# A change to a kernel

A Trainium2 kernel in raw Bass. Each change is traced through the code before it is run; then its result is given, and at the end why.

## The inputs

From the reference program:

~~~python
kernel_name = 'mk_seq_postln_d1_jaxref_r8_73ab13'
~~~

The reference program's inputs, by name, type and shape:

~~~text
L0_attn_x: float32 [2, 1024, 256]
L0_attn_qkv: float32 [256, 768]
L0_attn_o_proj: float32 [256, 256]
L0_attn_gamma: float32 [256]
L0_attn_beta: float32 [256]
L0_ffn_wq: float32 [256, 2048]
L0_ffn_bq: float32 [2048]
L0_ffn_wk: float32 [256, 2048]
L0_ffn_bk: float32 [2048]
L0_ffn_wv: float32 [256, 2048]
L0_ffn_bv: float32 [2048]
L0_ffn_wo: float32 [2048, 256]
L0_ffn_bo: float32 [256]
L0_ffn_ln1_w: float32 [256]
L0_ffn_ln1_b: float32 [256]
L0_ffn_ln2_w: float32 [256]
L0_ffn_ln2_b: float32 [256]
L0_ffn_w_gate: float32 [256, 4]
L0_ffn_we1: float32 [4, 256, 256]
L0_ffn_be1: float32 [4, 256]
L0_ffn_we2: float32 [4, 256, 256]
L0_ffn_be2: float32 [4, 256]
~~~

## The kernel

This version passes the check below. Parts that the changes do not touch are left out, as marked.

~~~python
from contextlib import ExitStack
import numpy as np
import concourse.bass as bass
from concourse import mybir
F32 = mybir.dt.float32
F32R = mybir.dt.float32r
BF16 = mybir.dt.bfloat16
ALU = mybir.AluOpType
ACT = mybir.ActivationFunctionType
AX = mybir.AxisListType
P = 128
BATCH, T, D = 2, 1024, 256
NT = T // P
KD = D // P
HEADS, HD = 16, 128
# ... lines 16 to 18 left out
CH = 512
NC = T // CH
TC = CH // P
MASKED = -1e30
S1_SCALE = 1.0 / 16.0
HEAD_SCALE = float(1.0 / np.sqrt(HD))
THETA = 10000.0
SECTIONS = ("S1", "PRO", "BODY", "LAST", "POST")
TG0 = [0, 1, 2, 3, 4, 6, 8, 10]
TG = [[i + 1] if i < 4 else [4, i - 3] for i in range(NT)]
NTG = 12
KEYS = [[(0, 256)], [(0, 256)], [(0, 384)], [(0, 512)],
# ... lines 31 to 39 stand in the diff
def _attention_uses(h, fills, ends):
    pv = lambda c: [("pv", x, c) for x in ((0, 1) if h is None else (h,))]
    wo = lambda c: [("wo", h, c, g) for g in range(2)]
    uses = []
    for i in range(NT):
        if i == TC:
            uses += pv(0)
        if i == TC + 1:
# ... lines 48 to 63 stand in the diff
class Count:
    def __init__(self, sem, s1=0, pro=0, body=0, last=0, post=0, step=1, lead=0):
        self.sem, self.body, self.step, self.lead = sem, body, step, lead
        n = dict(zip(SECTIONS, (s1, pro, body * (PAIRS - 1), last, post)))
        self.first = {s: sum(n[x] for x in SECTIONS[:k]) for k, s in enumerate(SECTIONS)}
        self.batch = sum(n.values())
    def at(self, w, n):
        passed = self.lead + self.first[w.section] + n + 1
        assert passed > 0
        return w.base(self.batch * self.step, self.body * self.step) + passed * self.step
class Where:
    def __init__(self, eng, b, section, it=0):
        self.eng, self.b, self.section, self.it, self.known = eng, b, section, it, {}
    def base(self, batch, turn):
        if (batch, turn) not in self.known:
            turns = self.it * turn if self.section == "BODY" else 0
            self.known[batch, turn] = self.eng.snap(self.b * batch + turns)
        return self.known[batch, turn]
    def place(self, use):
        return SHARED[self.section].index(use)
def build(nc, A):
    with ExitStack() as ctx:
# ... lines 86 to 109 left out
        stage = sb("stage", [P, NT, D])
        rows = sb("rows", [P, NT, D])
        acc = sb("acc", [P, NT, D])
# ... lines 113 to 119 left out
        v_hi = sb("v_hi", [P, NT, D], F32R)
# ... lines 121 to 164 left out
        x_ld = counted("x_ld", s1=2, step=16)
# ... lines 166 to 181 left out
        v_w = counted("v_w", lead=1, s1=1, pro=1, body=1)
# ... lines 183 to 186 left out
        s1_lo = counted("s1_lo", s1=8)
        qb_done = counted("qb_done", pro=6, body=8, last=2)
# ... lines 189 to 196 left out
        qk_lo_done = counted("qk_lo_done", pro=6, body=8, last=2)
        def slot_of(w, n):
            return (QK_SLOT0[w.section] + n) % QK_SLOTS
        def group_of(w, n):
            return QK["BODY" if n < 0 else w.section][n]
# ... lines 202 to 205 left out
        v_staged = counted("v_staged", s1=4, pro=4, body=4)
        v_hi_done = [counted("vA_hi", s1=2, pro=2, body=2), counted("vB_hi", s1=2, body=2, last=2)]
# ... lines 208 to 240 left out
        def _(sp):
            w_attn = A["L0_attn_qkv"]
            def first_loads():
                for dst, src in ((cos_t[:, :], A["rope_cos"]), (sin_t[:, :], A["rope_sin"])):
                    sp.dma_start(dst, src).then_inc(const_ld, 16)
                with nc.allow_non_contiguous_dma(reason="a few short vectors, once"):
                    for m, name in enumerate(("attn_gamma", "ffn_ln1_w", "ffn_ln2_w")):
                        sp.dma_start(ln_w[:, m, :], A["L0_" + name].rearrange("(k p) -> p k", p=P)).then_inc(const_ld, 16)
                    for m, name in enumerate(("attn_beta", "ffn_ln1_b", "ffn_ln2_b")):
                        sp.dma_start(ln_b[:, m, :], A["L0_" + name].rearrange("(k p) -> p k", p=P)).then_inc(const_ld, 16)
                    sp.dma_start(be1[:, :, :].rearrange("p e i -> p (e i)"),
                                 A["L0_ffn_be1"].rearrange("e (i p) -> p (e i)", p=P)).then_inc(const_ld, 16)
                    sp.dma_start(w_gate[:, :, :], A["L0_ffn_w_gate"].rearrange("(k p) e -> p k e", p=P)).then_inc(const_ld, 16)
                    sp.dma_start(bo[:, 0, :], A["L0_ffn_bo"].partition_broadcast(P)).then_inc(const_ld, 16)
            def at(offset):
                return offset if isinstance(offset, int) else sp.snap(offset)
            def load_qk(w, h, head):
                cols = bass.ds(at(head * HD), HD)
                sp.wait_ge(qk_w[h].sem, qk_w[h].at(w, -1))
                sp.dma_start(wqk_st[:, h, 0], A["L0_ffn_wq"][:, cols].rearrange("(k p) n -> p k n", p=P)).then_inc(qk_ld[h].sem, 16)
                sp.dma_start(wqk_st[:, h, 1], A["L0_ffn_wk"][:, cols].rearrange("(k p) n -> p k n", p=P)).then_inc(qk_ld[h].sem, 16)
                sp.dma_start(bqk_st[:, h, 0:1], A["L0_ffn_bq"][cols].unsqueeze(1)).then_inc(qk_ld[h].sem, 16)
                sp.dma_start(bqk_st[:, h, 1:2], A["L0_ffn_bk"][cols].unsqueeze(1)).then_inc(qk_ld[h].sem, 16)
            def load_v(w, pair):
                cols = bass.ds(at(pair * 2 * HD), 2 * HD)
                sp.wait_ge(v_staged.sem, v_staged.at(w, -1))
                sp.dma_start(wv_st[:, :, :], A["L0_ffn_wv"][:, cols].rearrange("(k p) n -> p k n", p=P)).then_inc(v_ld.sem, 16)
                sp.dma_start(bv[:, 0, :], A["L0_ffn_bv"][cols].partition_broadcast(P)).then_inc(v_ld.sem, 16)
            def load_wo(w, h, head):
                rows_ = bass.ds(at(head * HD), HD)
                sp.wait_ge(wo_w[h].sem, wo_w[h].at(w, -1))
                sp.dma_start(wo_st[:, h, :], A["L0_ffn_wo"][rows_, :]).then_inc(wo_ld[h].sem, 16)
            def swap(w, n):
                sp.wait_ge(qb_done.sem, qb_done.at(w, n))
                x = slot_of(w, n)
                half = HD // 2
                sp.dma_start(qs[0:half, x, :], qb[half:HD, x, :]).then_inc(swapped[x].sem, 16)
                sp.dma_start(qs[half:HD, x, :], qb[0:half, x, :]).then_inc(swapped[x].sem, 16)
            first_loads()
            sp.sem_inc(stored.sem, 16)
            with sp.Fori(0, BATCH) as b:
# ... lines 282 to 285 left out
                sp.dma_start(stage[:, :, :], x_rows).then_inc(x_ld.sem, 16)
                for h in range(2):
                    sp.wait_ge(qk_w[h].sem, qk_w[h].at(w, -1))
                    for j in range(2):
                        cols = slice(j * D + h * HD, j * D + (h + 1) * HD)
                        sp.dma_start(wqk_st[:, h, j], w_attn[:, cols].rearrange("(k p) n -> p k n", p=P)).then_inc(qk_ld[h].sem, 16)
                sp.wait_ge(v_w.sem, v_w.at(w, -1))
                sp.dma_start(wv_st[:, :, :], w_attn[:, 2 * D:3 * D].rearrange("(k p) n -> p k n", p=P)).then_inc(v_ld.sem, 16)
                for h in range(2):
                    sp.wait_ge(wo_w[h].sem, wo_w[h].at(w, -1))
                    sp.dma_start(wo_st[:, h, :], A["L0_attn_o_proj"][h * P:(h + 1) * P, :]).then_inc(wo_ld[h].sem, 16)
                sp.wait_ge(v_split[1].sem, v_split[1].at(w, 1))
                sp.dma_start(stage[:, :, :], x_rows).then_inc(x_ld.sem, 16)
# ... lines 299 to 321 left out
                sp.dma_start(stage[:, :, :].rearrange("p (e k) n -> p e k n", k=KD),
                             A["L0_ffn_we1"].rearrange("e (k p) n -> p e k n", p=P)).then_inc(we_ld.sem, 16)
                w = Where(sp, b, "POST")
                sp.wait_ge(we_lo.sem, we_lo.at(w, -1))
                sp.dma_start(stage[:, :, :].rearrange("p (e k) n -> p e k n", k=KD),
                             A["L0_ffn_we2"].rearrange("e (k p) n -> p e k n", p=P)).then_inc(we_ld.sem, 16)
                sp.wait_ge(rope_done.sem, rope_done.at(w, -1))
                sp.dma_start(be2[:, :, :], A["L0_ffn_be2"].partition_broadcast(P)).then_inc(be2_ld.sem, 16)
# ... lines 330 to 334 left out
        def _(pool):
# ... lines 336 to 363 left out
            def low_v_weights(w):
                pool.wait_ge(v_w_hi.sem, v_w_hi.at(w, 0))
                flat = "p k n -> p (k n)"
                pool.tensor_tensor(wv_lo[:, :, :].rearrange(flat), wv_st[:, :, :].rearrange(flat),
                                   wv_hi[:, :, :].rearrange(flat).bitcast(F32), ALU.subtract).then_inc(v_w.sem, 1)
            def low_wo(w, h):
                pool.wait_ge(wo_w_hi[h].sem, wo_w_hi[h].at(w, 0))
                pool.tensor_tensor(wo_lo[:, h], wo_st[:, h], wo_hi[:, h].bitcast(F32), ALU.subtract).then_inc(wo_w[h].sem, 1)
            def low_values(w, h):
                for c in range(NC):
                    pool.wait_ge(v_hi_done[h].sem, v_hi_done[h].at(w, c))
                    tiles, cols = slice(TC * c, TC * (c + 1)), slice(h * HD, (h + 1) * HD)
                    pool.tensor_tensor(v_lo[:, tiles, cols], stage[:, tiles, cols], v_hi[:, tiles, cols].bitcast(F32),
                                       ALU.subtract).then_inc(v_split[h].sem, 1)
# ... lines 378 to 384 stand in the diff
                h, g = group_of(w, n)
                pool.wait_ge(qk_hi_done.sem, qk_hi_done.at(w, n))
                hi, lo = ((q_hi, q_lo), (k_hi, k_lo))[g // 2]
# ... lines 388 to 399 stand in the diff
                hi = (q_hi, k_hi)[n]
                pool.tensor_tensor(lo[:, :, :].rearrange("p h n -> p (h n)"), stage[:, :, :].rearrange("p t n -> p (t n)"),
                                   hi[:, :, :].rearrange("p h n -> p (h n)").bitcast(F32),
                                   ALU.subtract).then_inc(we_lo.sem, 1)
            for count in (*qk_w, v_w, *wo_w, we_lo):
                pool.sem_inc(count.sem, count.lead)
            with pool.Fori(0, BATCH) as b:
                w = Where(pool, b, "S1")
# ... lines 408 to 410 left out
                low_v_weights(w)
                low_wo(w, 0)
                low_wo(w, 1)
                low_values(w, 0)
                low_values(w, 1)
                w = Where(pool, b, "PRO")
                scale_biases(w, 0, 3)
                low_qk_weights(w, 0)
                low_v_weights(w)
                scale_biases(w, 1, 3)
                low_qk_weights(w, 1)
# ... lines 422 to 460 stand in the diff
                low_expert(w, 1)
                for n in range(16):
                    pool.wait_ge(mid_hi.sem, mid_hi.at(w, n))
# ... lines 464 to 467 left out
        def _(act):
# ... lines 469 to 480 left out
            def add_bias(w, n):
                h, g = group_of(w, n)
                act.wait_ge(qk_mm.sem, qk_mm.at(w, n))
                if w.section != "PRO" or n >= QK_SLOTS:
                    act.wait_ge(qk_lo_done.sem, qk_lo_done.at(w, n - QK_SLOTS))
                j = g // 2
                act.activation(qb[:, slot_of(w, n), :], ps_m[:, w.place(("qk", h, g)) % 2, :], ACT.Identity,
                               bias=bqk[:, h, j:j + 1], scale=(HEAD_SCALE, 1.0)[j]).then_inc(qb_done.sem, 1)
            def high_qk(w, n):
                h, g = group_of(w, n)
                act.wait_ge(rope_done.sem, rope_done.at(w, n))
                hi = (q_hi, k_hi)[g // 2]
                act.activation(hi[:, h, g % 2 * CH:(g % 2 + 1) * CH], qb[:, slot_of(w, n), :],
                               ACT.Copy).then_inc(qk_hi_done.sem, 1)
            def high_qk_weights(w, h, last_dma, use):
                act.wait_ge(qk_ld[h].sem, qk_ld[h].at(w, last_dma))
                act.wait_ge(qk_mm.sem, qk_mm.at(w, use))
                flat = "p j k n -> p (j k n)"
                act.activation(wqk_hi[:, h].rearrange(flat), wqk_st[:, h].rearrange(flat),
                               ACT.Copy).then_inc(qk_w_hi[h].sem, 1)
            def high_v_weights(w, last_dma):
                act.wait_ge(v_ld.sem, v_ld.at(w, last_dma))
                act.wait_ge(v_mm.sem, v_mm.at(w, -1))
                flat = "p k n -> p (k n)"
                act.activation(wv_hi[:, :, :].rearrange(flat), wv_st[:, :, :].rearrange(flat),
                               ACT.Copy).then_inc(v_w_hi.sem, 1)
            def high_wo(w, h, use):
# ... lines 508 to 519 stand in the diff
                    act.wait_ge(t_mm.sem, t_mm.at(w, (n - i) // 8 * NTG + TG0[i - 1] - 1))
                elif w.section != "S1":
                    act.wait_ge(t_mm.sem, t_mm.at(w, (n - i) // 8 * NTG - (1 if i else 3)))
# ... lines 523 to 525 left out
            def high_p(w, t0, i):
                for j, size in enumerate(TG[i]):
                    n = t0 + TG0[i] + j
                    act.wait_ge(t_mm.sem, t_mm.at(w, n))
                    first = 4 * j + (4 if i < 4 else 0)
                    act.activation(pT_hi[:, first:first + size, i % 4 * P:(i % 4 + 1) * P],
                                   ps_t[:, n % 2, 0:size * P].rearrange("p (j q) -> p j q", q=P),
                                   ACT.Copy).then_inc(t_hi.sem, 1)
# ... lines 534 to 540 stand in the diff
                    elif ahead:
                        exponent(w, n0 + NT, 0, 1 - a)
                    if i == TC:
                        for j, (h, use) in enumerate(outs):
                            high_o(w, pv0 + j, h, ("pv", use, 0))
                    high_p(w, t0, i)
                    for other in others.get(i, ()):
# ... lines 548 to 553 stand in the diff
                    add_bias(w, n)
            def high_expert(w, n):
                act.wait_ge(we_ld.sem, we_ld.at(w, 0))
# ... lines 557 to 559 left out
                act.activation(hi[:, :, :].rearrange("p h n -> p (h n)"), stage[:, :, :].rearrange("p t n -> p (t n)"),
                               ACT.Copy).then_inc(we_hi.sem, 1)
            with act.Fori(0, BATCH) as b:
                w = Where(act, b, "S1")
                high_qk_weights(w, 0, 1, -1)
                high_qk_weights(w, 1, 1, -1)
                high_v_weights(w, 0)
                high_wo(w, 0, -1)
                high_wo(w, 1, -1)
# ... lines 569 to 620 stand in the diff
                act.wait_ge(gate_in.sem, gate_in.at(w, 0))
                act.activation(prob4[:, :, :], logit[:, :, :], ACT.Exp).then_inc(gate_exp.sem, 1)
                act.wait_ge(gate_in.sem, gate_in.at(w, 1))
# ... lines 624 to 632 left out
        def _(dve):
# ... lines 634 to 660 left out
            def low_qk_s1(w, n):
                dve.wait_ge(s1_hi.sem, s1_hi.at(w, n))
                hi, lo = ((q_hi, q_lo), (k_hi, k_lo))[n % 4 // 2]
                cols = slice(n % 2 * CH, (n % 2 + 1) * CH)
                dve.scalar_tensor_tensor(lo[:, n // 4, cols], ps_m[:, n % 2, :], S1_SCALE if n % 4 < 2 else 1.0,
                                         hi[:, n // 4, cols].bitcast(F32), ALU.mult,
                                         ALU.subtract).then_inc(s1_lo.sem, 1)
            def stage_values(w, g):
                dve.wait_ge(v_mm.sem, v_mm.at(w, g))
                src = ps_m[:, w.place(("v", g)) % 2, :].rearrange("p (t n) -> p t n", n=D)
                dst = stage[:, 2 * g:2 * g + 2, :]
                if w.section == "S1":
                    dve.tensor_copy(dst, src).then_inc(v_staged.sem, 1)
# ... lines 674 to 680 stand in the diff
                dve.wait_ge(cos_done.sem, cos_done.at(w, n))
                dve.tensor_tensor(qb[:, x, :], qb[:, x, :], qs[:, x, :], ALU.add).then_inc(rope_done.sem, 1)
            def row_max(w, n, i, a):
                dve.wait_ge(s_mm.sem, s_mm.at(w, n))
                k = (i + 1) * P
                dve.tensor_reduce(nmax[:, a, i:i + 1], ps_s[:, :, :].rearrange("p a n -> p (a n)")[:, i % 2 * T:i % 2 * T + k],
                                  AX.X, ALU.max, negate=True).then_inc(max_done.sem, 1)
            def low_p(w, t0, i):
                for j, size in enumerate(TG[i]):
                    n = t0 + TG0[i] + j
                    dve.wait_ge(t_hi.sem, t_hi.at(w, n))
                    first = 4 * j + (4 if i < 4 else 0)
                    part = (slice(None), slice(first, first + size), slice(i % 4 * P, (i % 4 + 1) * P))
                    dve.tensor_tensor(pT_lo[part], ps_t[:, n % 2, 0:size * P].rearrange("p (j q) -> p j q", q=P),
                                      pT_hi[part].bitcast(F32), ALU.subtract).then_inc(t_lo.sem, 1)
            def low_o(w, n, h, use):
                dve.wait_ge(o_hi.sem, o_hi.at(w, n))
                dve.tensor_tensor(oT_lo[:, h, :], ps_m[:, w.place(use) % 2, :], oT_hi[:, h, :].bitcast(F32),
                                  ALU.subtract).then_inc(o_lo.sem, 1)
            def accumulate(w, a, c, wo0, r0, use, base):
# ... lines 701 to 706 stand in the diff
                    if w.section != "S1":
                        dve.wait_ge(acc_done.sem, acc_done.at(w, n - 4))
                    for t in range(2):
                        tile = TC * c + 2 * g + t
                        last = dve.scalar_tensor_tensor(
                            acc[:, tile, :], ps_m[:, w.place(("wo", use, c, g)) % 2, t * D:(t + 1) * D],
                            rinv[:, a, tile:tile + 1], base[:, tile, :], ALU.mult, ALU.add)
                    last.then_inc(acc_done.sem, 1)
            def attention(w, a, n0, t0, pv0, wo0, r0, outs, use, ropes, values, base, ahead):
                for i in range(NT):
                    if i + 2 < NT:
                        row_max(w, n0 + i + 2, i + 2, a)
                    elif ahead:
                        row_max(w, n0 + i + 2, i + 2 - NT, 1 - a)
                    if i == TC:
                        for j, h in enumerate(outs):
                            low_o(w, pv0 + j, h, ("pv", h, 0))
                    if i == TC + 1:
                        accumulate(w, a, 0, wo0, r0, use, base)
                    low_p(w, t0, i)
                    if i in ropes:
                        rotate(w, ropes[i])
                    if i in values:
                        if values[i] == 0:
                            dve.wait_ge(v_split[1].sem, v_split[1].at(w, 1))
                        stage_values(w, values[i])
                for j, h in enumerate(outs):
                    low_o(w, pv0 + len(outs) + j, h, ("pv", h, 1))
                accumulate(w, a, 1, wo0, r0, use, base)
# ... lines 736 to 777 left out
            def mix(w, u):
                c, e = u // EXPERTS, u % EXPERTS
                for g in range(2):
# ... lines 781 to 784 left out
                    for t in range(2):
                        tile = TC * c + 2 * g + t
                        last = dve.scalar_tensor_tensor(acc[:, tile, :], ps_s[:, n % 4, t * D:(t + 1) * D],
                                                        comb[:, tile, e:e + 1], acc[:, tile, :], ALU.mult, ALU.add)
                    last.then_inc(mixed.sem, 1)
                dve.wait_ge(mixed.sem, mixed.at(w, 2 * u + 1))
                for t in range(TC):
                    tile = TC * c + t
                    last = dve.scalar_tensor_tensor(acc[:, tile, :], be2[:, e, :], comb[:, tile, e:e + 1],
                                                    acc[:, tile, :], ALU.mult, ALU.add)
                last.then_inc(bias2.sem, 1)
            with dve.Fori(0, BATCH) as b:
                w = Where(dve, b, "S1")
                dve.wait_ge(x_ld.sem, x_ld.at(w, 0))
                dve.wait_ge(stored.sem, stored.at(w, -1))
                norm(w, 0, stage, rows)
# ... lines 801 to 811 stand in the diff
                dve.tensor_tensor(acc[:, :, :], acc[:, :, :], stage[:, :, :], ALU.add).then_inc(added.sem, 1)
                dve.wait_ge(added.sem, added.at(w, 0))
                norm(w, 0, acc, x1)
                dve.wait_ge(norm_rows.sem, norm_rows.at(w, 7))
# ... lines 816 to 836 stand in the diff
                norm(w, 0, acc, rows)
                split_norm(w)
                dve.wait_ge(gate_mm.sem, gate_mm.at(w, 0))
                gating(w)
                dve.tensor_tensor(acc[:, :, :], acc[:, :, :], x1[:, :, :], ALU.add).then_inc(added.sem, 1)
# ... lines 842 to 851 left out
                norm(w, 1, acc, rows)
        @block.tensor
        def _(pe):
            pe.wait_ge(const_done, 3)
            pe.wait_ge(const_ld, 16 * SETUP_DMAS)
            def product(out, lhs, rhs, first, last):
                for k, (x, y) in enumerate(((0, 0), (0, 1), (1, 0))):
                    ins = pe.matmul(out, lhs[x], rhs[y], start=first and k == 0, stop=last and k == 2)
                return ins
            def norm_transpose(w, first_row):
                for u in range(4):
                    c, k = u // 2, u % 2
                    pe.wait_ge(norm_rows.sem, norm_rows.at(w, first_row + TC * (c + 1) - 1))
                    for t in range(TC):
                        last = pe.transpose(ps_s[:, u, t * P:(t + 1) * P], rows[:, TC * c + t, k * P:(k + 1) * P], ident[:, :])
                    last.then_inc(norm_T.sem, 1)
            def shared_bank(w, use):
                n = w.place(use)
                if n >= 2:
# ... lines 871 to 876 stand in the diff
                kind = SHARED[section][n][0]
                before = sum(u[0] == kind for u in SHARED[section][:n])
                if kind == "qk":
                    return (s1_lo if section == "S1" else qb_done), before
                return {"v": v_staged, "pv": o_lo, "wo": acc_done, "mid": gelu_done}[kind], before
            def project_qk(w, n):
                h, g = group_of(w, n)
                out = shared_bank(w, ("qk", h, g))
# ... lines 885 to 890 left out
            def project_v(w, g):
                out = shared_bank(w, ("v", g))
                for t in range(2):
                    rows_ = slice((2 * g + t) * P, (2 * g + t + 1) * P)
                    for k in range(KD):
                        last = product(out[:, t * D:(t + 1) * D], (hT_hi[:, k, rows_], hT_lo[:, k, rows_]),
                                       (wv_hi[:, k, :], wv_lo[:, k, :]), k == 0, k == KD - 1)
                last.then_inc(v_mm.sem, 1)
            def scores(w, n, i, halves):
                if w.section != "S1" or i >= 2:
                    pe.wait_ge(exp_done.sem, exp_done.at(w, n - 2))
                tile = slice(i * P, (i + 1) * P)
                for piece, (k0, width) in enumerate(KEYS[i]):
                    bank = ps_s[:, i % 2 * 2 + piece, :]
                    diagonal = k0 <= i * P < k0 + width
                    for m, h in enumerate(halves):
                        last = product(bank[:, 0:width], (q_hi[:, h, tile], q_lo[:, h, tile]),
                                       (k_hi[:, h, k0:k0 + width], k_lo[:, h, k0:k0 + width]),
                                       m == 0, m == len(halves) - 1 and not diagonal)
                    if diagonal:
                        last = pe.matmul(bank[:, i * P - k0:(i + 1) * P - k0], ident_bf[:, :], mask_bf[:, :],
                                         start=False, stop=True)
                last.then_inc(s_mm.sem, 1)
# ... lines 914 to 924 left out
            def outputs(w, c, h, t0):
                out = shared_bank(w, ("pv", h, c))
                pe.wait_ge(t_lo.sem, t_lo.at(w, t0 + (3, NTG - 1)[c]))
                tiles = TC * (c + 1)
                for j in range(tiles):
                    off = min(max(0, j - TC * c), 2) * P
                    slot = j + (4 if c == 0 else 0)
                    vals = slice(h * HD, (h + 1) * HD)
                    last = product(out[:, off:CH], (v_hi[:, j, vals], v_lo[:, j, vals]),
                                   (pT_hi[:, slot, off:CH], pT_lo[:, slot, off:CH]), j == 0, j == tiles - 1)
                last.then_inc(pv_mm.sem, 1)
            def out_project(w, c, halves, use, pv):
                for g in range(2):
                    out = shared_bank(w, ("wo", use, c, g))
                    if g == 0:
                        pe.wait_ge(o_lo.sem, o_lo.at(w, pv))
                    for t in range(2):
                        tile = slice((2 * g + t) * P, (2 * g + t + 1) * P)
                        for m, h in enumerate(halves):
# ... lines 944 to 952 stand in the diff
                        ahead(i + 2 - NT)
                    if i == TC:
                        v_ready(0)
                        for h in halves:
                            outputs(w, 0, h, t0)
                    if i == TC + 1:
                        wo_ready()
                        out_project(w, 0, halves, use, pv0 + np_ - 1)
                    transposes(w, n0 + i, t0, i)
                    for other in fill.get(i, ()):
                        other()
                for other in ends[:1]:
                    other()
                v_ready(1)
                for h in halves:
                    outputs(w, 1, h, t0)
                for other in ends[1:]:
                    other()
                out_project(w, 1, halves, use, pv0 + 2 * np_ - 1)
            for count in (v_mm, qk_mm, pv_mm, wo_mm):
                pe.sem_inc(count.sem, count.lead)
            with pe.Fori(0, BATCH) as b:
                w = Where(pe, b, "S1")
                norm_transpose(w, 0)
                pe.wait_ge(norm_lo.sem, norm_lo.at(w, 3))
                for n in range(8):
# ... lines 979 to 1012 stand in the diff
                            pe.wait_ge(ready.sem, ready.at(w, 0))
                        project_qk(w, n)
                    def values(g, ready=None):
                        if ready:
                            pe.wait_ge(ready.sem, ready.at(w, 0))
                        project_v(w, g)
                    fill_a = {0: [lambda: project(0)], 1: [lambda: project(1)]}
                    fill_b, ends_a, ends_b = {}, (), ()
                    if more:
                        for g, i in enumerate(V_STEPS["A"]):
                            fill_a[i] = [lambda g=g: values(g, None if g else v_w)]
                        ends_a = (lambda: project(2, qk_w[0]), lambda: project(3))
                        fill_b = {0: [lambda: project(4)], 1: [lambda: project(5)]}
                        for g, i in enumerate(V_STEPS["B"]):
# ... lines 1027 to 1041 stand in the diff
                    pair(Where(pe, b, "BODY", it), True)
                pair(Where(pe, b, "LAST"), False)
                w = Where(pe, b, "POST")
                norm_transpose(w, 0)
                pe.wait_ge(norm_lo.sem, norm_lo.at(w, 3))
                for t in range(NT):
                    for k in range(KD):
                        last = pe.matmul(ps_t[:, 0, t * EXPERTS:(t + 1) * EXPERTS],
                                         hf[:, k, t // TC, t % TC * P:(t % TC + 1) * P], w_gate[:, k, :],
# ... lines 1051 to 1108 left out
~~~

## The check

Each version is built for the chip and then run in the instruction-level simulator with its race detector on. The run must end, and the outputs must be finite and agree with the reference within bounds. A version can fail by a data race, a semaphore race, a deadlock, NaN or inf, wrong values, a read of memory that it has not written, or a refusal by the build. The simulator fills memory that was never written with NaN and refuses most reads of bytes that still belong to an earlier tile.

## Change 1, to the kernel above

~~~diff
--- before.py
+++ after.py
@@ -31,9 +31,9 @@
         [(0, 512), (512, 256)], [(0, 512), (512, 256)], [(0, 512), (512, 384)], [(0, 512), (512, 512)]]
 QK = {
     "S1": [(h, g) for h in range(2) for g in range(4)],
-    "PRO": [(0, 0), (0, 1), (0, 2), (0, 3), (1, 0), (1, 1)],
-    "BODY": [(1, 2), (1, 3), (0, 0), (0, 1), (0, 2), (0, 3), (1, 0), (1, 1)],
-    "LAST": [(1, 2), (1, 3)],
+    "PRO": [(0, 0), (0, 2), (0, 1), (0, 3), (1, 0), (1, 2)],
+    "BODY": [(1, 1), (1, 3), (0, 0), (0, 2), (0, 1), (0, 3), (1, 0), (1, 2)],
+    "LAST": [(1, 1), (1, 3)],
 }
 QK_SLOTS = 4
 QK_SLOT0 = {"PRO": 0, "BODY": len(QK["PRO"]) % QK_SLOTS, "LAST": len(QK["PRO"]) % QK_SLOTS}
@@ -48,16 +48,16 @@
             uses += wo(0)
         uses += fills.get(i, [])
     return uses + ends[:1] + pv(1) + ends[1:] + wo(1)
-FILL_B = {0: [("qk", 1, 2)], 1: [("qk", 1, 3)]}
-FILL_A = {0: [("qk", 0, 2)], 1: [("qk", 0, 3)]}
-V_STEPS = {"A": (5, 6), "B": (2, 3)}
+FILL_B = {0: [("qk", 1, 1)], 1: [("qk", 1, 3)]}
+FILL_A = {0: [("qk", 0, 1)], 1: [("qk", 0, 3)]}
+V_STEPS = {"A": (6, 7), "B": (3, 6)}
 SHARED = {
     "S1": [("qk", *x) for x in QK["S1"]] + [("v", g) for g in range(4)] + _attention_uses(None, {}, []),
-    "PRO": [("qk", *x) for x in QK["PRO"]] + [("v", g) for g in range(4)],
+    "PRO": [("qk", *x) for x in QK["PRO"][:4]] + [("v", g) for g in range(4)] + [("qk", *x) for x in QK["PRO"][4:]],
     "BODY": _attention_uses(0, {**FILL_B, **{i: [("v", g)] for g, i in enumerate(V_STEPS["A"])}},
-                            [("qk", 0, 0), ("qk", 0, 1)])
+                            [("qk", 0, 0), ("qk", 0, 2)])
     + _attention_uses(1, {**FILL_A, **{i: [("v", 2 + g)] for g, i in enumerate(V_STEPS["B"])}},
-                      [("qk", 1, 0), ("qk", 1, 1)]),
+                      [("qk", 1, 0), ("qk", 1, 2)]),
     "LAST": _attention_uses(0, FILL_B, []) + _attention_uses(1, {}, []),
     "POST": [("mid", n) for n in range(2 * 2 * EXPERTS)],
 }
@@ -378,7 +378,7 @@
             def rotate(w, n):
                 x = slot_of(w, n)
                 pool.wait_ge(swapped[x].sem, swapped[x].at(w, swap_event(w, n)))
-                c = n % 2
+                c = group_of(w, n)[1] % 2
                 pool.tensor_tensor(qs[:, x, :], qs[:, x, :], sin_t[:, c * CH:(c + 1) * CH],
                                    ALU.mult).then_inc(rot_done.sem, 1)
             def low_qk(w, n):
@@ -388,12 +388,6 @@
                 cols = slice(g % 2 * CH, (g % 2 + 1) * CH)
                 pool.tensor_tensor(lo[:, h, cols], qb[:, slot_of(w, n), :], hi[:, h, cols].bitcast(F32),
                                    ALU.subtract).then_inc(qk_lo_done.sem, 1)
-            def rope(w, groups):
-                for k, n in enumerate(groups):
-                    rotate(w, n)
-                    if k:
-                        low_qk(w, groups[k - 1])
-                low_qk(w, groups[-1])
             def low_expert(w, n):
                 pool.wait_ge(we_hi.sem, we_hi.at(w, 0))
                 lo = (q_lo, k_lo)[n]
@@ -422,39 +416,53 @@
                 norm_power(w, 0)
                 norm_power(w, 1)
                 low_wo(w, 0)
-                rope(w, (0, 1, 2, 3))
+                rotate(w, 0)
+                rotate(w, 1)
+                low_qk(w, 0)
+                rotate(w, 2)
+                low_qk(w, 1)
+                rotate(w, 3)
+                low_qk(w, 2)
                 low_values(w, 0)
+                low_qk(w, 3)
                 with pool.Fori(0, PAIRS - 1) as it:
                     w = Where(pool, b, "BODY", it)
                     rotate(w, -2)
+                    rotate(w, -1)
                     low_values(w, 1)
-                    rotate(w, -1)
+                    rotate(w, 0)
                     low_qk(w, -2)
-                    rotate(w, 0)
+                    rotate(w, 1)
                     low_qk(w, -1)
-                    rotate(w, 1)
+                    low_v_weights(w)
                     low_qk(w, 0)
-                    low_v_weights(w)
-                    low_qk(w, 1)
                     scale_biases(w, 0, 3)
                     low_qk_weights(w, 0)
                     low_wo(w, 1)
-                    rope(w, (2, 3, 4, 5))
+                    low_qk(w, 1)
+                    rotate(w, 2)
+                    rotate(w, 3)
+                    rotate(w, 4)
+                    low_qk(w, 2)
+                    rotate(w, 5)
+                    low_qk(w, 3)
+                    low_qk(w, 4)
                     scale_biases(w, 1, 3)
                     low_qk_weights(w, 1)
                     low_values(w, 0)
                     low_wo(w, 0)
+                    low_qk(w, 5)
                 w = Where(pool, b, "LAST")
                 rotate(w, -2)
+                rotate(w, -1)
                 low_values(w, 1)
-                rotate(w, -1)
+                rotate(w, 0)
                 low_qk(w, -2)
-                rotate(w, 0)
+                rotate(w, 1)
                 low_qk(w, -1)
-                rotate(w, 1)
                 low_qk(w, 0)
+                low_wo(w, 1)
                 low_qk(w, 1)
-                low_wo(w, 1)
                 low_expert(w, 0)
                 w = Where(pool, b, "POST")
                 norm_power(w, 0)
@@ -508,12 +516,11 @@
                 act.wait_ge(wo_ld[h].sem, wo_ld[h].at(w, 0))
                 act.wait_ge(wo_mm.sem, wo_mm.at(w, use))
                 act.activation(wo_hi[:, h], wo_st[:, h], ACT.Copy).then_inc(wo_w_hi[h].sem, 1)
-            def high_values(w, h, staged, used):
+            def high_values(w, h, c, staged, used):
                 act.wait_ge(pv_mm.sem, pv_mm.at(w, used))
-                for c in range(NC):
-                    act.wait_ge(v_staged.sem, v_staged.at(w, staged[c]))
-                    tiles, cols = slice(TC * c, TC * (c + 1)), slice(h * HD, (h + 1) * HD)
-                    act.activation(v_hi[:, tiles, cols], stage[:, tiles, cols], ACT.Copy).then_inc(v_hi_done[h].sem, 1)
+                act.wait_ge(v_staged.sem, v_staged.at(w, staged))
+                tiles, cols = slice(TC * c, TC * (c + 1)), slice(h * HD, (h + 1) * HD)
+                act.activation(v_hi[:, tiles, cols], stage[:, tiles, cols], ACT.Copy).then_inc(v_hi_done[h].sem, 1)
             def exponent(w, n, i, a):
                 act.wait_ge(max_done.sem, max_done.at(w, n))
                 if i >= 2:
@@ -534,7 +541,7 @@
             def high_o(w, n, h, use):
                 act.wait_ge(pv_mm.sem, pv_mm.at(w, n))
                 act.activation(oT_hi[:, h, :], ps_m[:, w.place(use) % 2, :], ACT.Copy).then_inc(o_hi.sem, 1)
-            def attention(w, a, n0, t0, pv0, outs, others, ends, ahead):
+            def attention(w, a, n0, t0, pv0, outs, others, ends, late, ahead):
                 for i in range(NT):
                     if i + 1 < NT:
                         exponent(w, n0 + i + 1, i + 1, a)
@@ -548,6 +555,8 @@
                         other()
                 for n in ends[:1]:
                     add_bias(w, n)
+                if late is not None:
+                    high_qk(w, late)
                 for j, (h, use) in enumerate(outs):
                     high_o(w, pv0 + len(outs) + j, h, ("pv", use, 1))
                 for n in ends[1:]:
@@ -569,52 +578,56 @@
                 norm_affine(w, 0)
                 for n in range(8):
                     high_qk_s1(w, n)
-                high_values(w, 0, (1, 3), -1)
-                high_values(w, 1, (1, 3), -1)
                 exponent(w, 0, 0, 0)
-                attention(w, 0, 0, 0, 0, [(0, 0), (1, 1)], {}, (), False)
+                values = {c: [lambda h=h, c=c: high_values(w, h, c, 2 * c + 1, -1) for h in range(2)] for c in range(NC)}
+                attention(w, 0, 0, 0, 0, [(0, 0), (1, 1)], values, (), None, False)
                 w = Where(act, b, "PRO")
                 high_qk_weights(w, 0, 3, -1)
                 high_v_weights(w, 1)
                 high_qk_weights(w, 1, 3, -1)
                 high_wo(w, 0, -1)
                 norm_affine(w, 1)
-                for n in range(6):
-                    add_bias(w, n)
-                    if 1 <= n <= 4:
-                        high_qk(w, n - 1)
-                high_values(w, 0, (1, 3), -1)
+                add_bias(w, 0)
+                for n in range(3):
+                    add_bias(w, n + 1)
+                    high_qk(w, n)
+                high_values(w, 0, 0, 1, -1)
+                high_values(w, 0, 1, 3, -1)
+                high_qk(w, 3)
                 exponent(w, 0, 0, 0)
+                add_bias(w, 4)
+                add_bias(w, 5)
                 def beside_a(w, more):
                     steps = {
-                        0: [lambda: add_bias(w, 0), lambda: high_values(w, 1, (-1, -1), -1)],
-                        1: [lambda: add_bias(w, 1), lambda: high_qk(w, -2)],
-                        2: [lambda: high_qk(w, -1)],
-                        3: [lambda: high_qk(w, 0)],
-                        4: [lambda: high_qk(w, 1)],
+                        0: [lambda: add_bias(w, 0), lambda: high_values(w, 1, 0, -1, -1)],
+                        1: [lambda: add_bias(w, 1), lambda: high_values(w, 1, 1, -1, -1)],
+                        2: [lambda: high_qk(w, -2)],
+                        3: [lambda: high_qk(w, -1)],
+                        4: [lambda: high_qk(w, 0)],
                         6: [lambda: high_wo(w, 1, -1)],
                     }
                     if more:
-                        steps[2].append(lambda: high_v_weights(w, 1))
+                        steps[3].append(lambda: high_v_weights(w, 1))
                         steps[5] = [lambda: high_qk_weights(w, 0, 3, -1)]
                     return steps
                 def beside_b(w):
                     return {
                         0: [lambda: add_bias(w, 4)],
-                        1: [lambda: add_bias(w, 5), lambda: high_qk(w, 2)],
-                        2: [lambda: high_qk(w, 3)],
-                        3: [lambda: high_qk(w, 4)],
-                        4: [lambda: high_qk(w, 5)],
-                        5: [lambda: high_values(w, 0, (3, 3), 1)],
-                        6: [lambda: high_qk_weights(w, 1, 3, 1), lambda: high_wo(w, 0, 3)],
+                        1: [lambda: add_bias(w, 5)],
+                        2: [lambda: high_qk(w, 2)],
+                        3: [lambda: high_qk(w, 3)],
+                        4: [lambda: high_qk(w, 4)],
+                        5: [lambda: high_qk_weights(w, 1, 3, 1)],
+                        6: [lambda: high_values(w, 0, 0, 1, 1)],
+                        7: [lambda: high_values(w, 0, 1, 3, 1), lambda: high_wo(w, 0, 3)],
                     }
                 with act.Fori(0, PAIRS - 1) as it:
                     w = Where(act, b, "BODY", it)
-                    attention(w, 0, 0, 0, 0, [(0, 0)], beside_a(w, True), (2, 3), True)
-                    attention(w, 1, 8, NTG, 2, [(1, 1)], beside_b(w), (6, 7), True)
+                    attention(w, 0, 0, 0, 0, [(0, 0)], beside_a(w, True), (2, 3), 1, True)
+                    attention(w, 1, 8, NTG, 2, [(1, 1)], beside_b(w), (6, 7), 5, True)
                 w = Where(act, b, "LAST")
-                attention(w, 0, 0, 0, 0, [(0, 0)], beside_a(w, False), (), True)
-                attention(w, 1, 8, NTG, 2, [(1, 1)], {}, (), False)
+                attention(w, 0, 0, 0, 0, [(0, 0)], beside_a(w, False), (), 1, True)
+                attention(w, 1, 8, NTG, 2, [(1, 1)], {}, (), None, False)
                 high_expert(w, 0)
                 w = Where(act, b, "POST")
                 norm_affine(w, 2)
@@ -674,7 +687,7 @@
                 else:
                     dve.tensor_tensor(dst, src, bv[:, :, :].to_broadcast([P, 2, D]), ALU.add).then_inc(v_staged.sem, 1)
             def rotate(w, n):
-                x, c = slot_of(w, n), n % 2
+                x, c = slot_of(w, n), group_of(w, n)[1] % 2
                 dve.wait_ge(rot_done.sem, rot_done.at(w, n))
                 dve.tensor_tensor(qb[:, x, :], qb[:, x, :], cos_t[:, c * CH:(c + 1) * CH],
                                   ALU.mult).then_inc(cos_done.sem, 1)
@@ -701,6 +714,8 @@
                 dve.wait_ge(exp_done.sem, exp_done.at(w, (r0 // 2) * NT + TC * c + TC - 1))
                 dve.reciprocal(rinv[:, a, TC * c:TC * (c + 1)], rsum[:, a, TC * c:TC * (c + 1)]).then_inc(rinv_done.sem, 1)
                 dve.wait_ge(rinv_done.sem, rinv_done.at(w, r0 + c))
+                if w.section == "S1":
+                    dve.wait_ge(x_ld.sem, x_ld.at(w, 1))
                 for g in range(2):
                     n = wo0 + 2 * c + g
                     dve.wait_ge(wo_mm.sem, wo_mm.at(w, n))
@@ -801,11 +816,10 @@
                 split_norm(w)
                 for n in range(8):
                     low_qk_s1(w, n)
+                row_max(w, 0, 0, 0)
+                row_max(w, 1, 1, 0)
                 for g in range(4):
                     stage_values(w, g)
-                row_max(w, 0, 0, 0)
-                row_max(w, 1, 1, 0)
-                dve.wait_ge(x_ld.sem, x_ld.at(w, 1))
                 attention(w, 0, 0, 0, 0, 0, 0, (0, 1), None, {}, {}, stage, False)
                 w = Where(dve, b, "PRO")
                 dve.wait_ge(acc_done.sem, acc_done.at(w, -1))
@@ -816,21 +830,25 @@
                 norm(w, 1, x1, rows)
                 dve.tensor_tensor(acc[:, :, :], x1[:, :, :], bo[:, :, :].to_broadcast([P, NT, D]), ALU.add).then_inc(added.sem, 1)
                 split_norm(w)
-                for g in range(4):
-                    rotate(w, g)
-                for g in range(4):
-                    stage_values(w, g)
+                rotate(w, 0)
+                rotate(w, 1)
+                stage_values(w, 0)
+                stage_values(w, 1)
+                rotate(w, 2)
+                stage_values(w, 2)
+                stage_values(w, 3)
+                rotate(w, 3)
                 dve.wait_ge(added.sem, added.at(w, 1))
                 row_max(w, 0, 0, 0)
                 row_max(w, 1, 1, 0)
                 with dve.Fori(0, PAIRS - 1) as it:
                     w = Where(dve, b, "BODY", it)
-                    attention(w, 0, 0, 0, 0, 0, 0, (0,), 0, {1: -2, 2: -1, 3: 0, 4: 1},
+                    attention(w, 0, 0, 0, 0, 0, 0, (0,), 0, {1: -2, 2: -1, 3: 0, 7: 1},
                               {i: g for g, i in enumerate(V_STEPS["A"])}, acc, True)
-                    attention(w, 1, 8, NTG, 2, 4, 2, (1,), 1, {1: 2, 2: 3, 3: 4, 4: 5},
+                    attention(w, 1, 8, NTG, 2, 4, 2, (1,), 1, {1: 2, 2: 3, 3: 4, 7: 5},
                               {i: 2 + g for g, i in enumerate(V_STEPS["B"])}, acc, True)
                 w = Where(dve, b, "LAST")
-                attention(w, 0, 0, 0, 0, 0, 0, (0,), 0, {1: -2, 2: -1, 3: 0, 4: 1}, {}, acc, True)
+                attention(w, 0, 0, 0, 0, 0, 0, (0,), 0, {1: -2, 2: -1, 3: 0, 7: 1}, {}, acc, True)
                 attention(w, 1, 8, NTG, 2, 4, 2, (1,), 1, {}, {}, acc, False)
                 w = Where(dve, b, "POST")
                 dve.wait_ge(acc_done.sem, acc_done.at(w, -1))
@@ -871,6 +889,7 @@
                     read, m = last_reader(w.section, n - 2)
                     pe.wait_ge(read.sem, read.at(w, m))
                 elif w.section in ("BODY", "LAST"):
+                    pe.wait_ge(qb_done.sem, qb_done.at(w, n - 2))
                     pe.wait_ge(acc_done.sem, acc_done.at(w, n - 2))
                 return ps_m[:, n % 2, :]
             def last_reader(section, n):
@@ -944,9 +963,11 @@
                             last = product(out[:, t * D:(t + 1) * D], (oT_hi[:, h, tile], oT_lo[:, h, tile]),
                                            (wo_hi[:, h, :], wo_lo[:, h, :]), m == 0, m == len(halves) - 1)
                     last.then_inc(wo_mm.sem, 1)
-            def attention(w, halves, use, n0, t0, pv0, fill, ends, ahead, v_ready, wo_ready):
+            def attention(w, halves, use, n0, t0, pv0, fill, ends, ahead, rest, v_ready, wo_ready):
                 np_ = len(halves)
                 for i in range(NT):
+                    if i + 2 == TC and rest is not None:
+                        pe.wait_ge(qk_lo_done.sem, qk_lo_done.at(w, rest))
                     if i + 2 < NT:
                         scores(w, n0 + i + 2, i + 2, halves)
                     elif ahead:
@@ -979,34 +1000,34 @@
                     if n % 4 == 0:
                         pe.wait_ge(qk_w[n // 4].sem, qk_w[n // 4].at(w, 0))
                     project_qk(w, n)
+                pe.wait_ge(s1_lo.sem, s1_lo.at(w, 7))
+                scores(w, 0, 0, (0, 1))
+                scores(w, 1, 1, (0, 1))
                 pe.wait_ge(v_w.sem, v_w.at(w, 0))
                 for g in range(4):
                     project_v(w, g)
-                pe.wait_ge(s1_lo.sem, s1_lo.at(w, 7))
-                scores(w, 0, 0, (0, 1))
-                scores(w, 1, 1, (0, 1))
                 def s1_values(c):
                     for h in range(2):
                         pe.wait_ge(v_split[h].sem, v_split[h].at(w, c))
                 def s1_weights():
                     for h in range(2):
                         pe.wait_ge(wo_w[h].sem, wo_w[h].at(w, 0))
-                attention(w, (0, 1), None, 0, 0, 0, {}, (), None, s1_values, s1_weights)
+                attention(w, (0, 1), None, 0, 0, 0, {}, (), None, None, s1_values, s1_weights)
                 w = Where(pe, b, "PRO")
                 norm_transpose(w, 8)
                 pe.wait_ge(norm_lo.sem, norm_lo.at(w, 3))
                 pe.wait_ge(qk_w[0].sem, qk_w[0].at(w, 0))
                 for n in range(4):
                     project_qk(w, n)
+                pe.wait_ge(v_w.sem, v_w.at(w, 0))
+                for g in range(4):
+                    project_v(w, g)
+                pe.wait_ge(qk_lo_done.sem, qk_lo_done.at(w, 1))
+                scores(w, 0, 0, (0,))
+                scores(w, 1, 1, (0,))
                 pe.wait_ge(qk_w[1].sem, qk_w[1].at(w, 0))
                 for n in range(4, 6):
                     project_qk(w, n)
-                pe.wait_ge(v_w.sem, v_w.at(w, 0))
-                for g in range(4):
-                    project_v(w, g)
-                pe.wait_ge(qk_lo_done.sem, qk_lo_done.at(w, 3))
-                scores(w, 0, 0, (0,))
-                scores(w, 1, 1, (0,))
                 def pair(w, more):
                     def project(n, ready=None):
                         if ready:
@@ -1027,15 +1048,15 @@
                             fill_b[i] = [lambda g=g: values(2 + g)]
                         ends_b = (lambda: project(6, qk_w[1]), lambda: project(7))
                     def scores_b(i):
-                        pe.wait_ge(qk_lo_done.sem, qk_lo_done.at(w, 1))
+                        pe.wait_ge(qk_lo_done.sem, qk_lo_done.at(w, -1))
                         scores(w, 8 + i, i, (1,))
                     def scores_next(i):
-                        pe.wait_ge(qk_lo_done.sem, qk_lo_done.at(w, 5))
+                        pe.wait_ge(qk_lo_done.sem, qk_lo_done.at(w, 3))
                         scores(w, 16 + i, i, (0,))
-                    attention(w, (0,), 0, 0, 0, 0, fill_a, ends_a, scores_b,
+                    attention(w, (0,), 0, 0, 0, 0, fill_a, ends_a, scores_b, -3,
                               lambda c: pe.wait_ge(v_split[0].sem, v_split[0].at(w, c - 2)),
                               lambda: pe.wait_ge(wo_w[0].sem, wo_w[0].at(w, -1)))
-                    attention(w, (1,), 1, 8, NTG, 2, fill_b, ends_b, scores_next if more else None,
+                    attention(w, (1,), 1, 8, NTG, 2, fill_b, ends_b, scores_next if more else None, 1,
                               lambda c: pe.wait_ge(v_split[1].sem, v_split[1].at(w, c)),
                               lambda: pe.wait_ge(wo_w[1].sem, wo_w[1].at(w, 0)))
                 with pe.Fori(0, PAIRS - 1) as it:
~~~

### Trace

1. Hunks in order.
 - `QK`: each head's order becomes q half 0, k half 0, q half 1, k half 1 (g = 0, 2, 1, 3).
 - `FILL_*`, `V_STEPS`, `SHARED`: the sequence of `ps_m` uses. PRO puts its last two projections after the values.
 - Pool `rotate`: cos/sin half from `group_of`. `rope` is removed and PRO, BODY, LAST are reordered by hand (`qs`, `q_lo`, `k_lo`, `v_lo`).
 - ACT: `high_values` handles one c; `attention` gains `late`; S1, PRO and the step tables are reordered.
 - DVE: `rotate`; the `x_ld` wait moves into `accumulate`; S1 and PRO order; rope steps.
 - PE: `shared_bank` gains a `qb_done` wait; `attention` gains `rest`; S1/PRO order; thresholds of `scores_b` and `scores_next`.

2. Does `SHARED` match PE order? PRO: projects 0..3 at places 0..3, values at 4..7, projects 4, 5 at 8, 9, equal to `QK["PRO"][:4]`, v, `[4:]`. BODY attention A: (1,1) place 0, (1,3) 1, pv 2, wo 3 and 4, v0 (step 6) 5, v1 (step 7) 6, (0,0) 7, pv 8, (0,2) 9, wo 10, 11. B: (0,1) 12, (0,3) 13, v2 (step 3) 14, pv 15, wo 16, 17, v3 (step 6) 18, (1,0) 19, pv 20, (1,2) 21, wo 22, 23. PE's `fill_a`, `ends_a`, `fill_b`, `ends_b` issue projects 0..7 at these points, and `group_of` maps them to the same pairs. All section lengths here are even, so banks alternate across section borders.

3. Who read banks 0 and 1 before BODY places 0 and 1? On the first trip, PRO places 8 and 9, drained by `add_bias` 4 and 5. `qb_done.at(w, n - 2)` for n = 0 gives 6 - 2 + 1 = 5 increments, which is PRO n = 4; n = 1 gives 6. On later trips the last users are wo, covered by `acc_done.at(w, n - 2)`. The added wait is what closes this bank hazard. Places 6, 7 were drained before 8, 9 by `v_staged` 2 and 3.

4. Are negative indices right? In BODY, n = -2, -1 is (1,0), (1,2), the same as PRO 4, 5 and as BODY 6, 7. `rest = -3` gives 6 - 3 + 1 = 4, PRO n = 3, group (0,3); on later trips it is BODY n = 5, again (0,3). `qk_lo_done` increments: 4 in PRO, 8 per BODY trip, 4 in LAST, the same total as `pro=6, body=8, last=2`. On each Pool section `low_qk` is issued in ascending n, so count and event agree.

5. Do scores read finished halves? `KEYS[0..3]` end at 256, 256, 384, 512, all within half 0. Tiles 0..3 are q half 0. `scores_next` waits for n = 3, so (0,0) and (0,2); `scores_b` waits for -1, so (1,0) and (1,2); PRO waits for 1. Tile 4 is issued at i = 2, after `if i + 2 == TC`, with `rest` -3 for head 0 and 1 for head 1: (0,3) and (1,3), Pool order implying (0,1) and (1,1). The new partial waits are sufficient.

6. Are the rope halves right? n % 2 would now be wrong: n = 1 is g = 2, half 0. Both Pool and DVE use `group_of(w, n)[1] % 2`, so g = 0, 2 take half 0 and g = 1, 3 half 1. `low_qk` and `high_qk` already take columns from g.

7. Deadlock in PRO? ACT: bias 0, bias 1, high 0, bias 2, high 1, bias 3, high 2, values c0, c1, high 3, exponent 0, bias 4, 5. High 2 needs DVE `rotate` 2, behind `stage_values` 0, 1, which need v places 4, 5, which need `qb_done` 2, 3, both already issued by ACT. Pool rotate 2 follows low 0, which needs high 0 only. Values c1 need stage 3, behind DVE rotate 2, met. High 3 needs rotate 3, after Pool low 1 and DVE stage 3. Exponent 0 needs scores 0, needing low 1. Bias 4 needs project 4 (`v_staged` 2, `qk_w[1]`) and low 0. No cycle.

8. BODY A. ACT step i's `high_qk` needs DVE step i - 1: -2 at 2 versus rope step 1, -1 at 3 versus 2, 0 at 4 versus 3. DVE step 3 needs `high_p` 3, issued by ACT before its step-4 work. Pool rotates -2, -1 precede `low_values(w, 1)`, whose two high parts come at ACT steps 0, 1. Late high 1 needs DVE rope 1 at step 7, behind `low_p` 7, whose `high_p` 7 is earlier on ACT; Pool rotate 1 precedes low -1. PE place 8 needs `v_staged` 1, also DVE step 7. Project 2 needs `qk_w[0]`, on Pool after low 0 and before low 1; place 9 needs `add_bias` 2, which ACT issues before the late high. Nothing there waits on itself.

9. BODY B, the steady trip. PE at i = 2 waits low 1; its high was issued at A's end, and Pool's `low_wo(w, 1)` before it needs `high_wo` from A step 6. Pool rotate 4 and 5 need biases 4, 5 (ACT steps 0, 1), whose slot waits are low 0 and low 1, both earlier on Pool. Lows 2, 3, 4 match highs at 2, 3, 4; weights of head 1 at ACT 5; values c0 at 6 need stage 1 from A; c1 at 7 needs stage 3 from DVE step 6, PE fill 6. Late high 5 needs DVE step 7, Pool rotate 5. Next trip's `add_bias` 1 waits for low 5, Pool's last item, which depends only on earlier ACT work. LAST repeats A with n = 0, 1 and no ends.

10. Could SP block? Its BODY lines are left out, and unchanged. The printed load helpers wait only on `at(w, -1)`, earlier events, and `add_bias` still runs in n order, so in-order swaps stay satisfiable; the weight conversions stay between the same two swaps in BODY (A end after them, B bias 6 after them).

11. Overwrites. `q_hi[:, 0]` halves are rewritten in B step 2 onward; ACT's `exponent` waits there already imply A's scores are over on PE. `v_hi` head 0 is rewritten after `pv_mm` 1, head 1 after -1. `stage` is rewritten only after `v_split[1]` 1, at values 0. `scale_biases(w, 1, 3)` now follows low 4, which implies `add_bias` 1 has read the old bias; the head 0 rescale follows low 0, after all its earlier readers. `qb`/`qs` slots keep the n - 4 wait.

12. S1. `stage_values` now follows `row_max` 0, 1, and PE issues scores before values; neither waits on the other's later item. The second x load waits for `v_split[1]` 1, fed by `high_values` at ACT steps 0 and 1; the first reader of reloaded `stage` is `accumulate` at step 5, which now waits `x_ld` 1. PE's `v_ready(0)` still waits both heads. ACT lambdas bind h and c by default arguments and run before `w` changes. No operand shape or engine changes.

13. Weighing: the riskiest new access is PE's early scores over half 0, closed by `qk_lo_done` 3, -1 and `rest`; the next is the first BODY bank reuse, closed by the added `qb_done` wait. No fault was found. The remaining doubt is the left-out SP order and the buffers declared out of sight. The forecast is a pass.

Verdict before the run: it passes the check (chance of passing: 88 in 100).

### Result

The version passed the check.

## Why change 1 passed

A near version deadlocked:

~~~text
DeadlockException: Deadlock detected!
simulate(): machine quiescent with 34 timeline(s) still parked — deadlock:
  core 0 I-100: parked on SemWait { wait: SyncWait { sync_type: semaphore, id: 144, ant_name: Some("vB_split"), wait_mode: sem_ge_reg, wait_value: None, wait_reg: Some("SP_tmp_97") }, receive_overhead_ns: 0 }
  core 0 I-1833: parked on SemWait { wait: SyncWait { sync_type: semaphore, id: 102, ant_name: Some("x_ld"), wait_mode: sem_ge_reg, wait_value: None, wait_reg: Some("DVE_tmp_1829") }, receive_overhead_ns: 11 }
[cut]
~~~

From that version to this one:

~~~diff
--- before.py
+++ after.py
@@ -715,4 +715,6 @@
                 dve.reciprocal(rinv[:, a, TC * c:TC * (c + 1)], rsum[:, a, TC * c:TC * (c + 1)]).then_inc(rinv_done.sem, 1)
                 dve.wait_ge(rinv_done.sem, rinv_done.at(w, r0 + c))
+                if w.section == "S1":
+                    dve.wait_ge(x_ld.sem, x_ld.at(w, 1))
                 for g in range(2):
                     n = wo0 + 2 * c + g
@@ -819,5 +821,4 @@
                 for g in range(4):
                     stage_values(w, g)
-                dve.wait_ge(x_ld.sem, x_ld.at(w, 1))
                 attention(w, 0, 0, 0, 0, 0, 0, (0, 1), None, {}, {}, stage, False)
                 w = Where(dve, b, "PRO")
~~~

The place that could break is S1's second x load. SP reloads `stage` only after `v_split[1].at(w, 1)`, so after Pool's `low_values(w, 1)` for c = 1. The change moves ACT's `high_values` for c = 1 into step 1 of `attention`, behind `exponent(w, n0 + i + 1, i + 1, a)`, which there is tile 2. That waits for `max_done` of `row_max` 2, which DVE issues at step 0 of its own `attention`.

The near version kept `dve.wait_ge(x_ld.sem, x_ld.at(w, 1))` before that `attention`. DVE then waits for SP, SP for Pool's split, Pool for ACT, and ACT for a `row_max` behind DVE's own wait. The message shows two ends: SP parked on `vB_split` and DVE on `x_ld`; that the ACT and Pool waits are among the cut entries is likely. In the old kernel ACT ran both `high_values` before its first `exponent`, which protected the early wait.

Here the wait stands in `accumulate` under `w.section == "S1"`, reached first at step TC + 1 = 5. By then DVE has issued `row_max` up to tile 7 and `low_p` for steps 0 to 4, so ACT can pass step 1. It still precedes the first read of the reloaded `stage` as `base`. The rule comes from the code: a wait in an engine's order must not precede work its own condition needs.

On a chip. No chip run of this version is shown, and a pass in the simulator leaves that open.

The trace in hindsight. Step 12 decided it: it followed the reload from `v_split[1]` 1 back to `high_values` "at ACT steps 0 and 1" and forward to `accumulate` "at step 5". It did not ask what the old position of the wait would do, so the cycle through `exponent` 2 and `row_max` 2 went unstated, and step 13 ranked other accesses as riskiest. The place numbers of step 2, the counts 5, 6 and 4 of steps 3 and 4, and the step indices of steps 7 to 9 recount correctly. Step 10 rested on left-out SP lines; the pass settles, for the simulator, its doubt that SP could block.

To carry over. When work is moved inside a pipelined loop, recheck every wait standing before that loop on the other engines: follow its condition back and see whether it now needs something the waiting engine issues only later.
